# Down-weight staging: split raw load, new block layout, and weight scaling moved from GpSimd to ScalarE

A Trainium2 kernel in raw Bass, reviewed for correctness before it was run.

## The reference

~~~python
import numpy as np
import jax
import jax.numpy as jnp
def _softmax(x, axis=-1):
    return jax.nn.softmax(x, axis=axis)
def _gelu(x):
    return jax.nn.gelu(x, approximate=True)
def _silu(x):
    return jax.nn.silu(x)
def _sigmoid(x):
    return jax.nn.sigmoid(x)
def _layernorm(x, axis=-1, eps=1e-05):
    m = jnp.mean(x, axis=axis, keepdims=True)
    v = jnp.var(x, axis=axis, keepdims=True)
    return (x - m) / jnp.sqrt(v + eps)
def _scatter_add(tgt, idx, src, axis=0):
    return tgt.at[idx].add(src)
def _segment_sum(src, seg, n):
    return jax.ops.segment_sum(src, seg, n)
kernel_name = 'mk_recurrent_d1_jaxref_r2_9564ea'
def setup_inputs(seed: int=0):
    np.random.seed(seed)
    _w = jnp.asarray
    def _L0_attn_setup():
        import jax, jax.numpy as jnp
        import numpy as np
        D_MODEL = 1024
        N_HEADS = 16
        HEAD_DIM = D_MODEL // N_HEADS
        SCALE = HEAD_DIM ** (-0.5)
        key = jax.random.key(seed)
        ks = jax.random.split(key, 9)
        B, L, D = (4, 2048, D_MODEL)
        s = 1.0 / np.sqrt(D)
        inp = {'x': jax.random.normal(ks[0], (B, L, D), dtype=jnp.float32)}
        inp['Wq'] = jax.random.normal(ks[1], (D, D), dtype=jnp.float32) * s
        inp['bq'] = jnp.zeros((D,), dtype=jnp.float32)
        inp['Wk'] = jax.random.normal(ks[2], (D, D), dtype=jnp.float32) * s
        inp['bk'] = jnp.zeros((D,), dtype=jnp.float32)
        inp['Wv'] = jax.random.normal(ks[3], (D, D), dtype=jnp.float32) * s
        inp['bv'] = jnp.zeros((D,), dtype=jnp.float32)
        inp['Wo'] = jax.random.normal(ks[4], (D, D), dtype=jnp.float32) * s
        inp['bo'] = jnp.zeros((D,), dtype=jnp.float32)
        return inp
    _L0_attn_in = _L0_attn_setup()
    def _L0_ffn_setup():
        import jax, jax.numpy as jnp
        import numpy as np
        E = 8
        K = 2
        CAP = 256
        H = 1024
        F = 4096
        key = jax.random.key(seed)
        ks = jax.random.split(key, 6)
        inp = {'hidden_states': jax.random.normal(ks[0], (2, 512, H), jnp.float32), 'router_w': jax.random.normal(ks[1], (E, H), jnp.float32) * (0.01 / np.sqrt(H)), 'w1': jax.random.normal(ks[2], (F, H), jnp.float32) * (1.0 / np.sqrt(H)), 'b1': jax.random.normal(ks[3], (F,), jnp.float32) * 0.01, 'w2': jax.random.normal(ks[4], (H, F), jnp.float32) * (1.0 / np.sqrt(F)), 'b2': jax.random.normal(ks[5], (H,), jnp.float32) * 0.01}
        return inp
    _L0_ffn_in = _L0_ffn_setup()
    _d = {'L0_attn_x': _L0_attn_in['x'], 'L0_attn_Wq': _L0_attn_in['Wq'], 'L0_attn_bq': _L0_attn_in['bq'], 'L0_attn_Wk': _L0_attn_in['Wk'], 'L0_attn_bk': _L0_attn_in['bk'], 'L0_attn_Wv': _L0_attn_in['Wv'], 'L0_attn_bv': _L0_attn_in['bv'], 'L0_attn_Wo': _L0_attn_in['Wo'], 'L0_attn_bo': _L0_attn_in['bo'], 'L0_ffn_router_w': _L0_ffn_in['router_w'], 'L0_ffn_w1': _L0_ffn_in['w1'], 'L0_ffn_b1': _L0_ffn_in['b1'], 'L0_ffn_w2': _L0_ffn_in['w2'], 'L0_ffn_b2': _L0_ffn_in['b2']}
    _x0 = _d['L0_attn_x']
    _d['L0_attn_x'] = jax.random.normal(jax.random.fold_in(jax.random.key(seed), 1), (4, 1024, 1024), dtype=_x0.dtype)
    del _x0
    return _d
def reference(L0_attn_x, L0_attn_Wq, L0_attn_bq, L0_attn_Wk, L0_attn_bk, L0_attn_Wv, L0_attn_bv, L0_attn_Wo, L0_attn_bo, L0_ffn_router_w, L0_ffn_w1, L0_ffn_b1, L0_ffn_w2, L0_ffn_b2):
    def _L0_attn_ref(x, Wq, bq, Wk, bk, Wv, bv, Wo, bo):
        import jax, jax.numpy as jnp
        import numpy as np
        D_MODEL = 1024
        N_HEADS = 16
        HEAD_DIM = D_MODEL // N_HEADS
        SCALE = HEAD_DIM ** (-0.5)
        B, L, D = x.shape
        H, Hd = (N_HEADS, HEAD_DIM)
        q = jnp.einsum('bld,ed->ble', x, Wq) + bq
        k = jnp.einsum('bld,ed->ble', x, Wk) + bk
        v = jnp.einsum('bld,ed->ble', x, Wv) + bv
        phi_q = jax.nn.elu(q) + 1.0
        phi_k = jax.nn.elu(k) + 1.0
        phi_q = phi_q.reshape(B, L, H, Hd)
        phi_k = phi_k.reshape(B, L, H, Hd)
        v = v.reshape(B, L, H, Hd)
        kv_sum = jnp.cumsum(phi_k * v, axis=1)
        context = (phi_q * kv_sum).reshape(B, L, D) * SCALE
        return jnp.einsum('bld,ed->ble', context, Wo) + bo
    def _L0_ffn_ref(hidden_states, router_w, w1, b1, w2, b2):
        import jax, jax.numpy as jnp
        import numpy as np
        E = 8
        K = 2
        CAP = 256
        H = 1024
        F = 4096
        orig_shape = hidden_states.shape
        x = hidden_states.reshape(-1, H)
        N = x.shape[0]
        logits = x @ router_w.T
        probs = jax.nn.softmax(logits, axis=-1)
        top_p, top_i = jax.lax.top_k(probs, K)
        expert_flat = top_i.T.reshape(-1)
        probs_flat = top_p.T.reshape(-1)
        token_idx = jnp.tile(jnp.arange(N), K)
        onehot = (expert_flat[:, None] == jnp.arange(E)[None, :]).astype(jnp.int32)
        pos = jnp.take_along_axis(jnp.cumsum(onehot, axis=0), expert_flat[:, None], axis=1)[:, 0] - 1
        keep = pos < CAP
        dest = expert_flat * CAP + pos
        dest_m = jnp.where(keep, dest, E * CAP)
        buf = jnp.zeros((E * CAP, H), x.dtype).at[dest_m].set(x[token_idx], mode='drop')
        h = jax.nn.gelu(buf @ w1.T + b1, approximate=False) @ w2.T + b2
        gathered = jnp.where(keep[:, None], h[jnp.where(keep, dest, 0)], 0.0) * probs_flat[:, None]
        out = jnp.zeros_like(x).at[token_idx].add(gathered)
        return out.reshape(orig_shape)
    x = L0_attn_x
    xn = _layernorm(x, axis=-1)
    s = _L0_attn_ref(xn, L0_attn_Wq, L0_attn_bq, L0_attn_Wk, L0_attn_bk, L0_attn_Wv, L0_attn_bv, L0_attn_Wo, L0_attn_bo)
    g = _silu(_L0_ffn_ref(xn, L0_ffn_router_w, L0_ffn_w1, L0_ffn_b1, L0_ffn_w2, L0_ffn_b2))
    x = x + s * g
    return x
_drawn_inputs = setup_inputs
def setup_inputs(seed=0):
    import zlib
    import numpy as np
    out = dict(_drawn_inputs(seed))
    spreads = {'L0_attn_bq': (0.0, 0.432),
     'L0_attn_bk': (0.0, 0.333),
     'L0_attn_bv': (0.0, 0.1),
     'L0_attn_bo': (0.0, 2.0)}
    factors = {'L0_ffn_b1': 8.0, 'L0_ffn_b2': 8.0}
    for name, (base, spread) in spreads.items():
        noise = np.random.default_rng([zlib.crc32(name.encode()), seed]).standard_normal(out[name].shape)
        drawn = base * np.exp(spread * noise) if base else spread * noise
        out[name] = jnp.asarray(drawn.astype(out[name].dtype))
    for name, factor in factors.items():
        out[name] = (out[name] * factor).astype(out[name].dtype)
    return out
~~~

## The kernel before

This version passed the check below.

Parts that the change does not touch are left out, as marked.

~~~python
from contextlib import ExitStack
import numpy as np
import concourse.bass as bass
from concourse import mybir
F32 = mybir.dt.float32
F16 = mybir.dt.float16
I32 = mybir.dt.int32
U32 = mybir.dt.uint32
ALU = mybir.AluOpType
ACT = mybir.ActivationFunctionType
AX = mybir.AxisListType
ds = bass.ds
P = 128
TOKENS, D, F = 4096, 1024, 4096
SEQ = 1024
EXPERTS, TOPK, CAPACITY = 8, 2, 256
HEAD_DIM = 64
SCALE = HEAD_DIM ** -0.5
EPS = 1e-5
TILES = TOKENS // P
TOKEN_BLOCKS = TOKENS // 512
SEQ_TILES = SEQ // P
CH = D // P
SLOTS = EXPERTS * CAPACITY
SLOT_TILES = SLOTS // P
BLOCK = 512
BLOCKS = SLOTS // BLOCK
WIDE = SLOTS + P
NO_ROW = 8192
GF = 512
ATT_GROUPS, FFN_GROUPS = D // GF, F // GF
GROUPS = ATT_GROUPS + FFN_GROUPS
HALVES = 2
STEPS = HALVES * GROUPS
QUADS = 2 * STEPS
PAIRS = 4
HALF_TILES = SLOT_TILES // HALVES
XS, WS, KVS = 2.0 ** 5, 2.0 ** 8, 2.0 ** 4
WM, CS, HS = 2.0 ** 6, 1.0, 2.0 ** 2
HI, LO = 0, 1
PASSES = ((HI, HI), (HI, LO), (LO, HI))
UP = (1, 2, 6, 7, 5, 4, 3)
DOWN = (2, 1, 6, 5, 3, 7, 4)
A_OF = {1: "11", 2: "12", 3: "S4", 4: "22", 5: "S1", 6: "S2", 7: "S3"}
B_OF = {1: "11", 2: "21", 3: "22", 4: "T4", 5: "T1", 6: "T2", 7: "T3"}
A_NAMES = ("11", "12", "S2", "S1", "S4", "S3", "22")
UP_A = [A_OF[p] for p in UP]
DOWN_A = [A_OF[p] for p in DOWN]
C11, C12, C21, C22 = range(4)
DOWN_INTO = (C11, C11, C21, C22, C12, C22, C21)
DOWN_STARTS = (True, True, False, False, False, True, False)
# ... lines 52 to 64 left out
def build(nc, x, x_t, w_kv, router, w_up, w_down, b_k, b_v, b_q, b_o, b_1, b_2, out):
    kvs_dram = nc.dram_tensor("kvs_dram", (CH, P, WIDE), F32, kind="Internal").ap()
    s_dram = nc.dram_tensor("s_dram", (SLOT_TILES, P, D), F32, kind="Internal").ap()
    meta_dram = nc.dram_tensor("meta_dram", (SLOTS, 2), I32, kind="Internal").ap()
    xop_dram = nc.dram_tensor("xop_dram", (7, P, 2, 4, BLOCK), F16, kind="Internal").ap()
    up_dram = nc.dram_tensor("up_dram", (2 * GROUPS, 7, P, 2, BLOCK), F16, kind="Internal").ap()
    down_dram = nc.dram_tensor("down_dram", (GROUPS, 7, P, 2, 2, BLOCK), F16, kind="Internal").ap()
    x_tiles = x.rearrange("(t p) d -> t p d", p=P)
    win_dram = kvs_dram.rearrange("c p s -> p c s")
    with ExitStack() as ctx:
        def sb(name, shape, dt):
            return ctx.enter_context(nc.sbuf_tensor(name, shape, dt))
        def sem(name):
            return ctx.enter_context(nc.semaphore(name))
# ... lines 79 to 91 left out
        N_STAGE, N_RAW = 11, 4
        acc = arena[:, 0:8192].rearrange("p (t c e) -> p t c e", t=PAIRS, c=4)
        t_stage = arena[:, 0:8192].bitcast(F16).rearrange("p (i h c s) -> p i h c s", i=4, h=2, c=4)
        w_stage = arena[:, 8192:8192 + N_STAGE * BLOCK].rearrange("p (b n) -> p b n", b=N_STAGE)
        up_blocks = arena[:, 13824:13824 + 5 * BLOCK].bitcast(F16).rearrange("p (j h n) -> p j h n", j=5, h=2)
        g_ops = arena[:, 16384:16384 + 14 * BLOCK].bitcast(F16).rearrange("p (i c h s) -> p i c h s", i=7, c=2, h=2)
# ... lines 98 to 101 left out
        HOLE = BLOCK // 2
# ... lines 103 to 110 left out
        X_AT = {"11": (0, 0), "21": (4, 0), "22": (4, BLOCK), "T3": (0, 3 * BLOCK), "T1": (0, 2 * BLOCK),
                "T2": (4, 2 * BLOCK), "T4": (4, 3 * BLOCK)}
        X_NAMES = list(X_AT)
        def x_op(name):
            c, s = X_AT[name]
            return xnT[:, :, c:c + 4, s:s + BLOCK]
        def x_sum(half, s, b):
            if half:
                return t_stage[:, 2 * s + b]
            return x_op((("T1", "T3"), ("T4", "T2"))[s][b])
        def up_stage(k):
            at = 0 if k % 2 else 4
            sums = 10 if k % 2 else 8
            return {"11": at, "12": at + 1, "S4": at + 1, "22": at + 2, "21": at + 3, "S3": at + 3,
                    "S2": sums, "S1": sums}
        def up_raw_stage(k):
            at = 0 if k % 2 else 4
            return w_stage[:, at:at + N_RAW, :]
        DOWN_STAGE = {"T2": 0, "T1": 0, "11": 2, "22": 4, "12": 6, "T3": 6, "21": 8, "T4": 8}
        RAW = ("21", "11", "22", "12")
        def w_block(b):
            return w_stage[:, b, :]
        def w_pair(name):
            return w_stage[:, DOWN_STAGE[name]:DOWN_STAGE[name] + 2, :]
        G_STAGE = {"11": 0, "12": 1, "S4": 1, "22": 2, "21": 3, "S3": 3, "S2": 4, "S1": 5}
        def g_block(name):
            return g_stage[:, G_STAGE[name], :]
        def in_rows(a):
            return a.rearrange("p (r s) -> p r s", r=8)
        def in_halves(a):
            return a.rearrange("p (r s) -> p r s", r=2)
# ... lines 142 to 146 left out
        def table(at, name_dims, **dims):
            n = int(np.prod(list(dims.values())))
            at += 1024 * CH
            return xnT_f[:, at:at + n].rearrange(name_dims, **dims)
# ... lines 151 to 168 left out
        EARLY = TOKEN_BLOCKS - 2
# ... lines 170 to 207 left out
        bank = [ctx.enter_context(nc.psum_tensor(f"pair{i}", [P, 2 * BLOCK], F32)) for i in range(4)]
        def out_bank(i):
            return bank[i // 2][:, (i % 2) * BLOCK:(i % 2 + 1) * BLOCK]
        FIRST_PAIRS = (2, 3, 0, 1)
# ... lines 212 to 228 left out
        stats_ready, var_ready, var_eps, rstd_ready = (sem(n) for n in ("stats_ready", "var_ready", "var_eps", "rstd_ready"))
        kx_ready, kxhi_ready, kxlo_ready = sem("kx_ready"), sem("kxhi_ready"), sem("kxlo_ready")
        stage_done, stage_dve, stage_act = sem("stage_done"), sem("stage_dve"), sem("stage_act")
        proj_done, proj_read = sem("proj_done"), sem("proj_read")
        kexp_ready, phik_ready = sem("kexp_ready"), sem("phik_ready")
        kv_ready, kvhi_ready, kvlo_ready = sem("kv_ready"), sem("kvhi_ready"), sem("kvlo_ready")
        win_ready, win_stored = sem("win_ready"), sem("win_stored")
        tail_stored = sem("tail_stored")
        sums_done, sums_stored = sem("sums_done"), sem("sums_stored")
        xsum_done, xsum_hi, xsum_lo = sem("xsum_done"), sem("xsum_hi"), sem("xsum_lo")
        xraw_saved, xsum_saved = sem("xraw_saved"), sem("xsum_saved")
        x_loaded = [sem(f"x_loaded{j}") for j in range(7)]
        up_raw, down_raw = [sem(f"up_raw{u}") for u in range(2)], sem("down_raw")
        up_scaled, down_scaled = sem("up_scaled"), sem("down_scaled")
        up_sum, down_sum = sem("up_sum"), sem("down_sum")
        up_hi, down_hi = sem("up_hi"), sem("down_hi")
        up_w, down_w = [sem(f"up_w{j}") for j in range(7)], [sem(f"down_w{j}") for j in range(7)]
        up_saved, down_saved = [sem(f"up_saved{j}") for j in range(7)], [sem(f"down_saved{j}") for j in range(7)]
        up_done, copy_ready, quad_sum, hidden = sem("up_done"), sem("copy_ready"), sem("quad_sum"), sem("hidden")
        kvq_loaded = [sem(f"kvq_loaded{f}") for f in range(2)]
        phi_ready, ctx_ready = sem("phi_ready"), sem("ctx_ready")
        g_sum, g_hi, g_lo = sem("g_sum"), sem("g_hi"), sem("g_lo")
        down_done, down_added = sem("down_done"), sem("down_added")
        b2_loaded, bo_loaded, s_stored = sem("b2_loaded"), sem("bo_loaded"), sem("s_stored")
        copied = sem("copied")
# ... lines 254 to 257 left out
        INV_XW = 1.0 / (XS * WS)
        INV_XM = 1.0 / (XS * WM)
# ... lines 260 to 265 left out
        def made(k):
            return ("11", "22", "12", "S2", "S1", "S4", "S3") if in_line(k) else DOWN_A_ORDER
        DOWN_A_ORDER = tuple(DOWN_A)
        def made_count(k, name):
            return 7 * k + made(k).index(name) + 1
        def ended_before(k):
            return k - 1 if k % (2 * GROUPS) and (k % 2 == 0 or k % (2 * GROUPS) == 1) else None
        def f_chunk(k, name):
            w = k // 2 % GROUPS
            w = w if w < ATT_GROUPS else w - ATT_GROUPS
            return 4 * w + 2 * (name[1] == "2") + k % 2
        def slots(k, name):
            at = (k // (2 * GROUPS)) * 2 * BLOCK + (name[0] == "2") * BLOCK
            return slice(at, at + BLOCK)
        VALUES = ("11", "22", "12", "21")
# ... lines 281 to 296 left out
        def _(sp):
# ... lines 298 to 343 left out
                at = nc.s_assert_within(kept + n * P, 0, SLOTS)
                sp.wait_ge(tail_stored, 16 * n + 16)
                apart(sp)
                sp.dma_start(win_dram[:, :, ds(at, P)], window[0]).then_inc(tail_stored, 16)
            sp.wait_ge(tail_stored, 16 * tails + 16)
            sp.nop().then_inc(sums_stored, 1)
            for s, names in enumerate((("T1", "T3"), ("T4", "T2"))):
                sp.wait_ge(xsum_lo, 8 * s + 8)
                for b, name in enumerate(names):
                    sp.dma_start(xop_dram[X_NAMES.index(name)], t_stage[:, 2 * s + b]).then_inc(xsum_saved, 16)
            def load_up_raw(k):
                sp.dma_start(up_raw_stage(k), w_up[k]).then_inc(up_raw[k % 2], 16)
            def load_down_raw(n):
                sp.dma_start(w_stage[:, 2:10, :], w_down[n]).then_inc(down_raw, 16)
            def save_up(k, products=range(7)):
                for j in products:
                    sp.wait_ge(up_w[j], 16 * (k + 1))
                    sp.dma_start(up_dram[k, j], up_ring(j)).then_inc(up_saved[j], 16)
            def save_down(n, products):
                for j in products:
                    sp.wait_ge(down_w[j], 16 * (n + 1))
                    sp.dma_start(down_dram[n, j], down_ring[:, j]).then_inc(down_saved[j], 16)
            def copy_rows(n):
                rows = TOKENS // 16
                sp.dma_start(out.rearrange("(n a r) d -> n a (r d)", n=16, a=16)[n],
                             x.rearrange("(n a r) d -> n a (r d)", n=16, a=16)[n]).then_inc(copied, 16)
# ... lines 370 to 382 left out
                for j in range(7):
                    sp.wait_ge(down_done, 28 * (n - 1) + 4 * j + 4)
                    sp.dma_start(down_ring[:, j], down_dram[n - GROUPS, j]).then_inc(down_w[j], 16)
            def load_s(half, tiles):
                for i in tiles:
                    sp.dma_start(fs(i, half), s_dram[HALF_TILES * half + i]).then_inc(fs_loaded[i], 16)
            def load_b2(half):
                sp.wait_ge(ctx_ready, 16 * (half + 1))
                sp.dma_start(b2_row, b_2.rearrange("o (r s) -> o r s", r=4).to_broadcast((P, 4, HOLE))).then_inc(b2_loaded, 16)
            save_up(0)
            load_up_raw(2)
            save_up(1)
            save_up(2)
            load_down_raw(0)
            for n in range(GROUPS):
                save_down(n, range(4))
                if n < GROUPS - 1:
                    load_up_raw(2 * n + 3)
                save_down(n, range(4, 7))
                if n < GROUPS - 2:
                    load_up_raw(2 * n + 4)
                if n < GROUPS - 1:
                    if n >= 1:
                        copy_rows(2 * n - 2)
                        copy_rows(2 * n - 1)
                    save_up(2 * n + 3)
                    if n == ATT_GROUPS - 1:
                        save_s(n)
                        load_b2(0)
                    if n < GROUPS - 2:
                        save_up(2 * n + 4)
                    load_down_raw(n + 1)
                if n == GROUPS - 2:
                    for j in range(7):
                        sp.wait_ge(up_done, 7 * (2 * GROUPS - 1) + j + 1)
                        if j == 0:
                            sp.wait_ge(xsum_saved, 64)
                            sp.wait_ge(xraw_saved, 96)
                        name = B_OF[UP[j]]
# ... lines 422 to 436 left out
            for n in range(n0, STEPS):
                if n == n0:
                    load_up(2 * n + 2)
                if n < STEPS - 1:
# ... lines 441 to 445 left out
                    if n < STEPS - 2:
                        load_up(2 * n + 4)
                else:
                    sp.wait_ge(up_done, 7 * QUADS)
                    sp.wait_ge(s_stored, 128)
# ... lines 451 to 454 left out
        def _(pool):
# ... lines 456 to 495 left out
            nc.gpsimd.memset(kv_hl[:, :, :], 0.0).then_inc(kvlo_ready, 2)
            pool.wait_ge(tables_ready, 1)
            pairs = pool.value_load(loops_i[0:1, 0:1], min_val=1, max_val=TILES // 2)
            with pool.Fori(0, pairs) as g:
                for u in range(2):
                    reciprocal_deviation(u, 2 * g + u + 3)
            def chain_up(k, i):
                pool.wait_ge(up_sum, 4 * k + i)
            def sums_up(k):
                b = up_stage(k)
                pool.wait_ge(up_raw[k % 2], 16 * (k // 2 + 1))
                if k == 0:
                    nc.gpsimd.tensor_scalar(up_raw_stage(0), up_raw_stage(0), WM, None, ALU.mult).then_inc(up_scaled, 1)
                    pool.wait_ge(up_scaled, 1)
                nc.gpsimd.tensor_tensor(w_block(b["S3"]), w_block(b["11"]), w_block(b["21"]), ALU.subtract).then_inc(up_sum, 1)
                chain_up(k, 1)
                if k >= 2:
                    pool.wait_ge(up_w[UP_A.index("S1")], 16 * (k - 1))
                nc.gpsimd.tensor_tensor(w_block(b["S2"]), w_block(b["22"]), w_block(b["S3"]), ALU.subtract).then_inc(up_sum, 1)
            def sums_up_late(k):
                b = up_stage(k)
                chain_up(k, 2)
                pool.wait_ge(up_w[UP_A.index("12")], 16 * (k + 1))
                nc.gpsimd.tensor_tensor(w_block(b["S4"]), w_block(b["12"]), w_block(b["S2"]), ALU.subtract).then_inc(up_sum, 1)
                chain_up(k, 3)
                pool.wait_ge(up_w[UP_A.index("S2")], 16 * (k + 1))
                nc.gpsimd.tensor_tensor(w_block(b["S1"]), w_block(b["S2"]), w_block(b["11"]), ALU.add).then_inc(up_sum, 1)
            def low_up_first(j):
                pool.wait_ge(up_hi, j + 1)
                nc.gpsimd.tensor_tensor(up_ring(j)[:, LO, :], w_block(up_stage(0)[UP_A[j]]), up_ring(j)[:, HI, :],
                                        ALU.subtract).then_inc(up_w[j], 16)
            def low_down(n, j):
                name = B_OF[DOWN[j]]
                pool.wait_ge(down_hi, 7 * n + j + 1)
                nc.gpsimd.tensor_tensor(down_ring[:, j, :, LO, :], w_pair(name), down_ring[:, j, :, HI, :],
                                        ALU.subtract).then_inc(down_w[j], 16)
            def down(n):
                def chain(i):
                    pool.wait_ge(down_sum, 4 * n + i)
                pool.wait_ge(down_raw, 16 * (n + 1))
                for name in RAW:
                    nc.gpsimd.tensor_scalar(w_pair(name), w_pair(name), WM, None, ALU.mult).then_inc(down_scaled, 1)
                low_down(n, 0)
                pool.wait_ge(down_scaled, 4 * n + 4)
                nc.gpsimd.tensor_tensor(w_pair("T3"), w_pair("22"), w_pair("12"), ALU.subtract).then_inc(down_sum, 1)
                low_down(n, 1)
                chain(1)
                pool.wait_ge(up_w[UP_A.index("S4")], 16 * (2 * n + 2))
                nc.gpsimd.tensor_tensor(w_pair("T2"), w_pair("T3"), w_pair("11"), ALU.add).then_inc(down_sum, 1)
                low_down(n, 2)
                chain(2)
                nc.gpsimd.tensor_tensor(w_pair("T4"), w_pair("21"), w_pair("T2"), ALU.subtract).then_inc(down_sum, 1)
                chain(3)
                nc.gpsimd.tensor_tensor(w_pair("T1"), w_pair("22"), w_pair("T2"), ALU.subtract).then_inc(down_sum, 1)
                for j in range(3, 7):
                    low_down(n, j)
            def place_meta(tiles):
                for t in tiles:
                    pool.indirect_dma_start(
                        meta_dram, bass.IndirectOffsetOnAxis(ap=slot_i[:, t:t + 1].bitcast(U32), axis=0), meta[:, t, :],
                        None, bounds_check=SLOTS - 1, oob_is_err=False).then_inc(meta_stored, 16)
            def bias_s(half, i):
                pool.wait_ge(fs_loaded[i], 16 * (half + 1))
                nc.gpsimd.tensor_tensor(fs(i, half), fs(i, half), bo_row, ALU.add).then_inc(fs_biased, 1)
            def add_rows(half, i):
                st = HALF_TILES * half + i
                pool.wait_ge(fin_ready, st + 1)
                pool.indirect_dma_start(
                    out, bass.IndirectOffsetOnAxis(ap=meta_s[:, st, 0:1].bitcast(U32), axis=0), fs(i, half), None,
                    bounds_check=TOKENS - 1, oob_is_err=False, compute_op=ALU.add).then_inc(fin_stored[i], 16)
            sums_up(0)
# ... lines 567 to 603 left out
        def _(act):
            def high_wkv(q):
                act.wait_ge(wkv_loaded[q], 16)
                nc.scalar.activation(wkv[:, q, HI, :], kv_stage[q], ACT.Copy, scale=WS).then_inc(wkv_hi, 1)
            for b in range(TOKEN_BLOCKS):
                act.wait_ge(scores_done, b + 1)
                if b >= 2:
                    act.wait_ge(logits_done, b - 1)
                nc.scalar.activation(by_expert[b % 2][0:EXPERTS + 1, :], scores(b % 2), ACT.Copy).then_inc(scores_read, 1)
                if b < EARLY:
                    high_wkv(b)
            for u in range(2):
                act.wait_ge(kx_ready, u + 1)
                nc.scalar.activation(x_hl[u][:, HI, :], x_in[u], ACT.Copy, scale=XS).then_inc(kxhi_ready, 1)
            for q in range(EARLY, CH + EARLY):
                high_wkv(q)
            def copy(dst, src):
                return nc.scalar.activation(dst, src, ACT.Copy)
            act.wait_ge(tables_ready, 1)
            for s in (0, 2):
# ... lines 624 to 628 left out
            with act.Fori(0, pairs) as g:
                for u in range(2):
# ... lines 631 to 645 left out
                    act.wait_ge(kx_ready, t + 3)
                    nc.scalar.activation(x_hl[u][:, HI, :], x_in[u], ACT.Copy, scale=XS).then_inc(kxhi_ready, 1)
                    for half in range(2):
                        act.wait_ge(kv_ready, 2 + 2 * t + half + 1)
                        e = slice(half * BLOCK, (half + 1) * BLOCK)
                        nc.scalar.activation(kv_hl[:, HI, e], v_raw[:, e], ACT.Copy, scale=KVS).then_inc(kvhi_ready, 1)
            act.wait_ge(biases_loaded, 32)
            def high_x_sum(i):
                half, s, c, b = 1 - i // 16, i % 16 // 8, i % 8 // 2, i % 2
                act.wait_ge(xsum_done, i + 1)
                nc.scalar.activation(x_sum(half, s, b)[:, HI, c, :], out_bank(2 * c + b), ACT.Copy).then_inc(xsum_hi, 1)
            def high_up(k, j):
                name = UP_A[j]
                if name in ("11", "12", "22"):
                    if k == 0:
                        act.wait_ge(up_scaled, 1)
                    else:
                        act.wait_ge(up_raw[k % 2], 16 * (k // 2 + 1))
                else:
                    act.wait_ge(up_sum, 4 * k + ("S3", "S2", "S4", "S1").index(name) + 1)
                if k:
                    act.wait_ge(up_done, 7 * (k - 1) + j + 1)
                    act.wait_ge(up_saved[j], 16 * k)
                nc.scalar.activation(up_ring(j)[:, HI, :], w_block(up_stage(k)[name]), ACT.Copy,
                                     scale=WM if k else 1.0).then_inc(up_hi, 1)
            def high_down(n, j):
                name = B_OF[DOWN[j]]
                if name in ("11", "21", "22"):
                    act.wait_ge(down_scaled, 4 * n + RAW.index(name) + 1)
                else:
                    act.wait_ge(down_sum, 4 * n + ("T3", "T2", "T4", "T1").index(name) + 1)
                if n:
                    act.wait_ge(down_done, 28 * (n - 1) + 4 * j + 4)
                    act.wait_ge(down_saved[j], 16 * n)
                else:
                    act.wait_ge(sums_stored, 1)
                nc.scalar.activation(down_ring[:, j, :, HI, :], w_pair(name), ACT.Copy).then_inc(down_hi, 1)
            def keep_product(k, i, dst, j):
                act.wait_ge(up_done, 7 * k + j + 1)
                src = chain_bank(k)
                nc.scalar.activation(dst, in_rows(src), ACT.Copy).then_inc(copy_ready, 1)
            def keep_p1(k):
                if k:
# ... lines 689 to 708 left out
            def value(k, i):
                name = VALUES[i]
                if name == "21":
# ... lines 712 to 714 left out
                    src = chain_bank(k)
                else:
                    act.wait_ge(quad_sum, 4 * k + {"11": 1, "22": 3, "12": 4}[name])
                    src = g_block(name)
                col = f_chunk(k, name)
                if is_attention(k // 2):
# ... lines 721 to 726 left out
                    if i:
                        act.wait_ge(phi_ready, a)
                    nc.scalar.activation(copy_a, in_rows(src), ACT.Exp, bias=bq_c[:, col:col + 1], scale=INV_XM)
                    nc.scalar.activation(g_block(name), src, ACT.Relu, bias=bq_c[:, col:col + 1], scale=INV_XM)\
                      .then_inc(hidden, 1)
                    if i in (1, 2):
                        load_kvq(k, i + 1)
                else:
                    nc.scalar.activation(g_block(name), src, ACT.Gelu, bias=b1_c[:, col:col + 1], scale=INV_XM)\
                      .then_inc(hidden, 1)
            def high_g(k, name):
# ... lines 738 to 740 left out
                elif is_attention(n):
                    act.wait_ge(ctx_ready, 4 * attention_quad(k) + VALUES.index(name) + 1)
                else:
                    act.wait_ge(hidden, 4 * k + VALUES.index(name) + 1)
                if n:
                    act.wait_ge(down_done, 28 * n if in_line(k) else 28 * (n - 1) + 4 * DOWN_A.index(name) + 4)
                nc.scalar.activation(g_ops[:, A_NAMES.index(name), k % 2, HI, :], g_block(name), ACT.Copy,
                                     scale=CS if is_attention(n) else HS).then_inc(g_hi, 1)
            def gate(half, i):
                st = HALF_TILES * half + i
                act.wait_ge(meta_loaded, 16)
                act.wait_ge(down_added, 14 * (GROUPS * (half + 1) - 1) + (14 if i >= PAIRS else 10))
                row = acc[:, i % PAIRS, 2 * (i // PAIRS):2 * (i // PAIRS) + 2, :].rearrange("p c e -> p (c e)")
                nc.scalar.activation(row, row, ACT.Silu, scale=meta_s[:, st, 1:2].bitcast(F32)).then_inc(gate_ready, 1)
            act.wait_ge(xsum_done, 1)
            act.dma_start(up_raw_stage(0), w_up[0]).then_inc(up_raw[0], 16)
            act.dma_start(up_raw_stage(1), w_up[1]).then_inc(up_raw[1], 16)
            for name in ("11", "21", "22"):
                c, s = X_AT[name]
                for h in (HI, LO):
                    act.dma_start(xop_dram[X_NAMES.index(name), :, h], xnT[:, h, c:c + 4, s + 2 * BLOCK:s + 3 * BLOCK])\
                       .then_inc(xraw_saved, 16)
            for i in range(16):
                high_x_sum(i)
            act.wait_ge(xraw_saved, 96)
            for i in range(16, 32):
                high_x_sum(i)
                if i >= 20 and i % 2 == 0 and i < 30:
                    high_up(0, (i - 20) // 2)
            act.wait_ge(scaled, 1)
            nc.scalar.activation(logits[:, :, :], logits[:, :, :], ACT.Exp)
            nc.scalar.activation(prob[:, :, :], prob[:, :, :], ACT.Exp).then_inc(probs_ready, 1)
            act.wait_ge(xsum_lo, 32)
            for j in (5, 6):
                high_up(0, j)
            def quad(k):
                half, e = k // (2 * GROUPS), ended_before(k)
                n = k // 2
                ups = half == 0 and (k == 0 or k % 2 == 1 and k < 2 * GROUPS - 1)
                downs = half == 0 and (k % 2 == 0 and k >= 2 or k == 2 * GROUPS - 1)
                m = n if k == 2 * GROUPS - 1 else n - 1
                if e is not None:
                    high_g(e, "S2")
                keep_p1(k)
                if e is not None:
                    for name in ("S1", "S4", "S3"):
                        high_g(e, name)
                if ups:
                    high_up(k + 1, 0)
                if half and k == 2 * GROUPS:
                    for i in range(PAIRS, HALF_TILES):
                        gate(0, i)
                value(k, 0)
                if ups:
                    high_up(k + 1, 1)
                keep_p16(k)
                if ups:
                    high_up(k + 1, 2)
                if in_line(k):
                    high_g(k, "11")
                if ups:
                    high_up(k + 1, 3)
                keep_p165(k)
                if downs:
                    high_down(m, 0)
                value(k, 1)
                if ups:
                    high_up(k + 1, 4)
                if downs:
                    high_down(m, 1)
                if in_line(k):
                    high_g(k, "22")
                value(k, 2)
                if ups:
                    high_up(k + 1, 5)
                value(k, 3)
                if in_line(k):
                    high_g(k, "12")
                if ups:
                    high_up(k + 1, 6)
            def down(n):
                half = n // GROUPS
                last = n % GROUPS == GROUPS - 1
                k = 2 * n + 2
                downs = half == 0
                ups = half == 0 and not last
                if last:
# ... lines 828 to 830 left out
                for j in range(7):
                    if downs:
                        for i in ((2,), (3,), (4, 5), (6,), (), (), ())[j]:
                            high_down(n, i)
                    if not last:
                        high_g(k, DOWN_A[j])
# ... lines 837 to 842 left out
            for half in range(HALVES):
                n0 = half * GROUPS
                if half == 0:
                    quad(2 * n0)
                else:
                    quad(2 * n0)
                quad(2 * n0 + 1)
# ... lines 850 to 858 left out
        def _(dve):
# ... lines 860 to 867 left out
            dve.wait_ge(sums_w_done, 1)
            own.link(nc.vector.tensor_scalar(rw_sum[:, :], bank[3][:, 0:EXPERTS], -1.0 / D, None, ALU.mult))
            def stats_x(u, n, loaded):
                dve.wait_ge(kx_loaded[u], loaded)
# ... lines 872 to 926 left out
            for e in range(EXPERTS):
                ins = nc.vector.tensor_scalar(place[:, 1, e, :], place[:, 1, e, :], running[:, 0, e, TILES - 1:TILES],
                                              None, ALU.add)
            own.link(ins)
            own.link(nc.vector.scalar_tensor_tensor(flat4(place), flat4(place), float(CAPACITY), flat4(chosen),
# ... lines 932 to 945 left out
            own.link(nc.vector.scalar_tensor_tensor(rank_kept[:, 0:TILES], rank[:, 0:TILES], 1.0, kept,
                                                    ALU.add, ALU.mult))
            own.link(nc.vector.tensor_scalar(rank_kept[:, 0:TILES], rank_kept[:, 0:TILES], -1.0, None, ALU.add))
            def kept_columns(u, col):
                return nc.vector.tensor_scalar(select[u][:, 1, :], iota[:, :], rank_kept[:, ds(col, 1)], None,
                                               ALU.is_equal)
            kept_columns(0, 0).then_inc(select_ready, 1)
# ... lines 953 to 959 left out
            own.link(nc.vector.scalar_tensor_tensor(start, start, -float(NO_ROW), kept, ALU.add, ALU.mult))
            own.link(nc.vector.tensor_scalar(start, start, float(NO_ROW), None, ALU.add))
            nc.vector.tensor_copy(slot_i[:, :], start)
            last_tile, count = small[:, 5, :], small[:, 6, :]
# ... lines 964 to 991 left out
            def sums(u, t, n):
# ... lines 993 to 1002 left out
                dve.wait_ge(stage_dve, 3 * t + 3)
                nc.vector.tensor_scalar(carry[:, :], w[:, :, P - 1], go_on[:, ds(t, 1)], None, ALU.mult)\
                  .then_inc(win_ready, 1)
            with dve.Fori(0, pairs) as g:
                for u in range(2):
# ... lines 1008 to 1023 left out
                    kept_columns(u, t + 2)
                    nc.vector.tensor_scalar(upto[u][:, :], iota[:, :], rank[:, ds(t, 1)], None, ALU.is_ge)
                    for half in range(2):
                        dve.wait_ge(kexp_ready, 2 * t + half + 1)
# ... lines 1028 to 1074 left out
            def low_up(k, j):
                dve.wait_ge(up_hi, 7 * k + j + 1)
                nc.vector.scalar_tensor_tensor(up_ring(j)[:, LO, :], w_block(up_stage(k)[UP_A[j]]), WM,
                                               up_ring(j)[:, HI, :], ALU.mult, ALU.subtract).then_inc(up_w[j], 16)
            def c11(k):
# ... lines 1080 to 1129 left out
            def add_down(n, j, h):
# ... lines 1131 to 1148 left out
                else:
                    dve.wait_ge(down_added, 14 * n + 2 * j + h - 1)
                    scale = 1.0 / ((CS if is_attention(n) else HS) * WM)
                    ins = nc.vector.scalar_tensor_tensor(to, src, scale, to, ALU.mult, ALU.add)
                ins.then_inc(down_added, 1)
            def result(half, i):
# ... lines 1155 to 1159 left out
            def quad(k):
                half, e = k // (2 * GROUPS), ended_before(k)
                ups = half == 0 and (k == 0 or k % 2 == 1 and k < 2 * GROUPS - 1)
                if e is not None:
                    s3(e)
                    s2(e)
# ... lines 1166 to 1169 left out
                c11(k)
                if e is not None:
                    low_g(e, "S4")
                    low_g(e, "S3")
# ... lines 1174 to 1203 left out
            def down(n):
# ... lines 1205 to 1208 left out
                if last:
# ... lines 1210 to 1214 left out
                    for name in ("S2", "S1", "S4", "S3"):
                        low_g(e, name)
                else:
                    s3(k)
                    s2(k)
# ... lines 1220 to 1251 left out
        def _(pe):
# ... lines 1253 to 1349 left out
            for half in (1, 0):
                def x_raw(name, h, c):
                    cc, at = (0 if name[0] == "1" else 4) + c, 2 * BLOCK * half + (BLOCK if name[1] == "2" else 0)
                    return xnT[:, h, cc, at:at + BLOCK]
                for s in range(2):
                    for c in range(4):
                        for b in range(2):
# ... lines 1357 to 1360 left out
                            for m, (name, plus) in enumerate(terms):
                                for h in (HI, LO):
                                    ins = mm(out_bank(2 * c + b), (ident if plus else nident)[:, :], x_raw(name, h, c),
                                             start=(s == 0 and m == 0 and h == HI),
                                             stop=(m == len(terms) - 1 and h == LO), skip_group_check=True)
# ... lines 1366 to 1426 left out
                        quad(2 * n + 3)
def kernel(L0_attn_x, L0_attn_Wq, L0_attn_bq, L0_attn_Wk, L0_attn_bk, L0_attn_Wv, L0_attn_bv, L0_attn_Wo,
           L0_attn_bo, L0_ffn_router_w, L0_ffn_w1, L0_ffn_b1, L0_ffn_w2, L0_ffn_b2):
    import concourse.bacc as bacc
    from concourse.bass_utils import run_bass_kernel_spmd
    def rows_in(w):
        return np.asarray(w).T.reshape(-1, P, w.shape[0])
    def up_weights(w):
        a = rows_in(w).reshape(2, 4, P, -1, 2, 2, P).transpose(3, 5, 4, 0, 2, 1, 6).reshape(-1, 2, 2, P, BLOCK)
        return np.stack([a[:, 0, 0], a[:, 0, 1], a[:, 1, 1], a[:, 1, 0]], axis=2)
    def down_weights(w):
        b = rows_in(w).reshape(-1, 2, 2, P, 2, BLOCK)
        return np.concatenate([b[:, 0, :, :, 0], b[:, 1, :, :, 1], b[:, 0, :, :, 1], b[:, 1, :, :, 0]], axis=1)\
            .transpose(0, 2, 1, 3)
    def columns(b):
        return np.asarray(b).reshape(-1, P).T
    arrays = {
        "x": np.asarray(L0_attn_x).reshape(TOKENS, D),
        "x_t": np.asarray(L0_attn_x).reshape(TOKEN_BLOCKS, BLOCK, CH, P).transpose(0, 3, 2, 1),
        "w_kv": np.concatenate([rows_in(L0_attn_Wk), rows_in(L0_attn_Wv)]),
        "router": rows_in(L0_ffn_router_w).transpose(1, 0, 2),
        "w_up": np.concatenate([up_weights(L0_attn_Wq), up_weights(L0_ffn_w1)]),
        "w_down": np.concatenate([down_weights(L0_attn_Wo), down_weights(L0_ffn_w2)]),
        "b_k": np.asarray(L0_attn_bk).reshape(1, D), "b_v": np.asarray(L0_attn_bv).reshape(1, D),
        "b_q": columns(L0_attn_bq), "b_o": np.asarray(L0_attn_bo).reshape(1, D),
        "b_1": columns(L0_ffn_b1), "b_2": np.asarray(L0_ffn_b2).reshape(1, D),
    }
    arrays = {n: np.ascontiguousarray(a) for n, a in arrays.items()}
    nc = bacc.Bacc("TRN2", target_bir_lowering=False, num_devices=1)
    args = [nc.dram_tensor(n, a.shape, F32, kind="ExternalInput").ap() for n, a in arrays.items()]
    out = nc.dram_tensor("out", (TOKENS, D), F32, kind="ExternalOutput").ap()
# ... lines 1458 to 1461 left out
~~~

## The change

The change takes the multiply by WM off the GpSimd queue: ScalarE now scales the raw down weights in `scale_down`, and the first raw up block as well. The "21" pair of each down group, which the first product needs, gets its own earlier DMA, `load_down_first`, with its own semaphore, so `high_down(m, 0)` can start before the other three pairs arrive. The staging blocks and the host packing are reordered to 21, 11, 22, 12, and both transfers are contiguous.

~~~diff
--- before.py
+++ after.py
@@ -125,9 +125,9 @@
                     "S2": sums, "S1": sums}
         def up_raw_stage(k):
             at = 0 if k % 2 else 4
             return w_stage[:, at:at + N_RAW, :]
-        DOWN_STAGE = {"T2": 0, "T1": 0, "11": 2, "22": 4, "12": 6, "T3": 6, "21": 8, "T4": 8}
+        DOWN_STAGE = {"T2": 0, "T1": 0, "21": 2, "T4": 2, "11": 4, "22": 6, "12": 8, "T3": 8}
         RAW = ("21", "11", "22", "12")
         def w_block(b):
             return w_stage[:, b, :]
         def w_pair(name):
@@ -237,9 +237,9 @@
         sums_done, sums_stored = sem("sums_done"), sem("sums_stored")
         xsum_done, xsum_hi, xsum_lo = sem("xsum_done"), sem("xsum_hi"), sem("xsum_lo")
         xraw_saved, xsum_saved = sem("xraw_saved"), sem("xsum_saved")
         x_loaded = [sem(f"x_loaded{j}") for j in range(7)]
-        up_raw, down_raw = [sem(f"up_raw{u}") for u in range(2)], sem("down_raw")
+        up_raw, down_raw = [sem(f"up_raw{u}") for u in range(2)], [sem(f"down_raw{u}") for u in range(2)]
         up_scaled, down_scaled = sem("up_scaled"), sem("down_scaled")
         up_sum, down_sum = sem("up_sum"), sem("down_sum")
         up_hi, down_hi = sem("up_hi"), sem("down_hi")
         up_w, down_w = [sem(f"up_w{j}") for j in range(7)], [sem(f"down_w{j}") for j in range(7)]
@@ -352,10 +352,12 @@
                 for b, name in enumerate(names):
                     sp.dma_start(xop_dram[X_NAMES.index(name)], t_stage[:, 2 * s + b]).then_inc(xsum_saved, 16)
             def load_up_raw(k):
                 sp.dma_start(up_raw_stage(k), w_up[k]).then_inc(up_raw[k % 2], 16)
+            def load_down_first(n):
+                sp.dma_start(w_stage[:, 2:4, :], w_down[n, :, 0:2]).then_inc(down_raw[0], 16)
             def load_down_raw(n):
-                sp.dma_start(w_stage[:, 2:10, :], w_down[n]).then_inc(down_raw, 16)
+                sp.dma_start(w_stage[:, 4:10, :], w_down[n, :, 2:8]).then_inc(down_raw[1], 16)
             def save_up(k, products=range(7)):
                 for j in products:
                     sp.wait_ge(up_w[j], 16 * (k + 1))
                     sp.dma_start(up_dram[k, j], up_ring(j)).then_inc(up_saved[j], 16)
@@ -391,8 +393,9 @@
                 sp.dma_start(b2_row, b_2.rearrange("o (r s) -> o r s", r=4).to_broadcast((P, 4, HOLE))).then_inc(b2_loaded, 16)
             save_up(0)
             load_up_raw(2)
             save_up(1)
+            load_down_first(0)
             save_up(2)
             load_down_raw(0)
             for n in range(GROUPS):
                 save_down(n, range(4))
@@ -405,8 +408,9 @@
                     if n >= 1:
                         copy_rows(2 * n - 2)
                         copy_rows(2 * n - 1)
                     save_up(2 * n + 3)
+                    load_down_first(n + 1)
                     if n == ATT_GROUPS - 1:
                         save_s(n)
                         load_b2(0)
                     if n < GROUPS - 2:
@@ -504,9 +508,8 @@
             def sums_up(k):
                 b = up_stage(k)
                 pool.wait_ge(up_raw[k % 2], 16 * (k // 2 + 1))
                 if k == 0:
-                    nc.gpsimd.tensor_scalar(up_raw_stage(0), up_raw_stage(0), WM, None, ALU.mult).then_inc(up_scaled, 1)
                     pool.wait_ge(up_scaled, 1)
                 nc.gpsimd.tensor_tensor(w_block(b["S3"]), w_block(b["11"]), w_block(b["21"]), ALU.subtract).then_inc(up_sum, 1)
                 chain_up(k, 1)
                 if k >= 2:
@@ -531,11 +534,8 @@
                                         ALU.subtract).then_inc(down_w[j], 16)
             def down(n):
                 def chain(i):
                     pool.wait_ge(down_sum, 4 * n + i)
-                pool.wait_ge(down_raw, 16 * (n + 1))
-                for name in RAW:
-                    nc.gpsimd.tensor_scalar(w_pair(name), w_pair(name), WM, None, ALU.mult).then_inc(down_scaled, 1)
                 low_down(n, 0)
                 pool.wait_ge(down_scaled, 4 * n + 4)
                 nc.gpsimd.tensor_tensor(w_pair("T3"), w_pair("22"), w_pair("12"), ALU.subtract).then_inc(down_sum, 1)
                 low_down(n, 1)
@@ -667,8 +667,13 @@
                     act.wait_ge(up_done, 7 * (k - 1) + j + 1)
                     act.wait_ge(up_saved[j], 16 * k)
                 nc.scalar.activation(up_ring(j)[:, HI, :], w_block(up_stage(k)[name]), ACT.Copy,
                                      scale=WM if k else 1.0).then_inc(up_hi, 1)
+            def scale_down(n, names):
+                for name in names:
+                    u = 0 if name == RAW[0] else 1
+                    act.wait_ge(down_raw[u], 16 * (n + 1))
+                    nc.scalar.activation(w_pair(name), w_pair(name), ACT.Copy, scale=WM).then_inc(down_scaled, 1)
             def high_down(n, j):
                 name = B_OF[DOWN[j]]
                 if name in ("11", "21", "22"):
                     act.wait_ge(down_scaled, 4 * n + RAW.index(name) + 1)
@@ -759,8 +764,10 @@
                 c, s = X_AT[name]
                 for h in (HI, LO):
                     act.dma_start(xop_dram[X_NAMES.index(name), :, h], xnT[:, h, c:c + 4, s + 2 * BLOCK:s + 3 * BLOCK])\
                        .then_inc(xraw_saved, 16)
+            act.wait_ge(up_raw[0], 16)
+            nc.scalar.activation(up_raw_stage(0), up_raw_stage(0), ACT.Copy, scale=WM).then_inc(up_scaled, 1)
             for i in range(16):
                 high_x_sum(i)
             act.wait_ge(xraw_saved, 96)
             for i in range(16, 32):
@@ -793,22 +800,26 @@
                 value(k, 0)
                 if ups:
                     high_up(k + 1, 1)
                 keep_p16(k)
+                if downs:
+                    scale_down(m, ("21",))
+                    high_down(m, 0)
                 if ups:
                     high_up(k + 1, 2)
                 if in_line(k):
                     high_g(k, "11")
                 if ups:
                     high_up(k + 1, 3)
                 keep_p165(k)
                 if downs:
-                    high_down(m, 0)
+                    scale_down(m, ("11",))
+                    high_down(m, 1)
                 value(k, 1)
                 if ups:
                     high_up(k + 1, 4)
                 if downs:
-                    high_down(m, 1)
+                    scale_down(m, ("22", "12"))
                 if in_line(k):
                     high_g(k, "22")
                 value(k, 2)
                 if ups:
@@ -1435,9 +1446,9 @@
         a = rows_in(w).reshape(2, 4, P, -1, 2, 2, P).transpose(3, 5, 4, 0, 2, 1, 6).reshape(-1, 2, 2, P, BLOCK)
         return np.stack([a[:, 0, 0], a[:, 0, 1], a[:, 1, 1], a[:, 1, 0]], axis=2)
     def down_weights(w):
         b = rows_in(w).reshape(-1, 2, 2, P, 2, BLOCK)
-        return np.concatenate([b[:, 0, :, :, 0], b[:, 1, :, :, 1], b[:, 0, :, :, 1], b[:, 1, :, :, 0]], axis=1)\
+        return np.concatenate([b[:, 1, :, :, 0], b[:, 0, :, :, 0], b[:, 1, :, :, 1], b[:, 0, :, :, 1]], axis=1)\
             .transpose(0, 2, 1, 3)
     def columns(b):
         return np.asarray(b).reshape(-1, P).T
     arrays = {
~~~

## The check

The check is the build for the chip, then a run in the instruction-level simulator with its race detector on. The run must end, and the outputs must be finite and agree with the reference within bounds. The ways it can end:

A. it passes
B. a data race: two accesses to the same memory (SBUF, PSUM or DRAM) that nothing orders, a PSUM bank conflict among them
C. a semaphore race: a wait that different increments can meet, or an increment or clear that is not ordered with a wait and can change what the wait sees
D. deadlock or hang: instructions wait on each other for ever, whether the build finds the cycle, the simulator stops, or the run times out
E. NaN or inf turns up in an output or on the way
F. wrong values: finite, but they differ from the reference by more than the check allows
G. a read of memory that was never written or still holds another tile's data, or an access out of bounds
H. the build refuses the kernel: no space, an operand or instruction that the hardware rules do not allow, or a check of the builder such as low-precision accumulation
I. the chip stops the program with an error

## The review, before the run

**Host packing and shapes: safe.** `down_weights` now concatenates 21, 11, 22, 12. `w_down[n, :, 0:2]` lands in blocks 2-3 ("21") and `w_down[n, :, 2:8]` in blocks 4-9 ("11" 4, "22" 6, "12" 8). `DOWN_STAGE` agrees.

**Numerics: safe.** WM is 64, so an fp32 `ACT.Copy` with `scale=WM` is exact, as the GpSimd multiply was.

**First up block: safe.** ScalarE waits `up_raw[0]` for 16, scales blocks 4-7 and raises `up_scaled` once. GpSimd in `sums_up(0)` and `high_up(0, ...)` both wait for that 1.

**down_raw counts: safe.** Each of the two semaphores gets 16 per group, and `scale_down` waits `16 * (n + 1)`. The next group's load follows `save_up(2n+3)`, which depends on ScalarE work issued after those waits.

**down_scaled counts: safe.** There are four increments per group in `RAW` order: 21, then 11, then 22 and 12. `high_down` waits index + 1, and T3 on GpSimd waits `4 * n + 4`. The dropped `down_raw` wait on GpSimd is implied by `down_hi` and `down_scaled`.

**Early load against up k=2n+1: safe.** `load_down_first` overwrites blocks 2-3 ("22", "21"/"S3" of an odd k) only after `save_up` of that k has waited on all seven `up_w`. By then every high, low and sum read is done.

**Deadlock: none found.** `scale_down(0, ("21",))` in `quad(2)` needs `save_up(1)`. The "11" scale needs `save_up(2)`, whose highs are issued in `quad(1)`. `high_down(m, 0)` moves earlier but, beyond its own `down_scaled`, needs only the preceding group's `down_done` and `down_saved` (for m = 0, `sums_stored`).

**Reuse of blocks 2-3 by the next odd up load: least trusted.** `up_raw_stage(k)` for odd k is still blocks 0-3. SP still does `save_down(n, range(4))`, then `load_up_raw(2 * n + 3)`. That load has no wait of its own, so only `down_w[0..3]` protect blocks 0-3.

By `DOWN`, j = 0..6 are 21, 11, T2, T1, 22, T3, T4. Under the old layout, blocks 0-1 were T2/T1 and blocks 2-3 were "11". All of these are finished at j=3, so the early reload was sound. T4 lived in blocks 8-9.

Under the new layout `"21": 2, "T4": 2` puts T4 in blocks 2-3. T4 is product j=6, the last one.

Take n=0. GpSimd writes T4 and T1, then runs `low_down(0, 3)`, which brings `down_w[3]` to 16. SP passes `save_down(0, range(4))` and issues `load_up_raw(3)` into blocks 0-3. Two reads of T4 are still to come:
- ScalarE `high_down(0, 6)`, which `down(n)` issues at its fourth step, after products 4 and 5;
- GpSimd `low_down(0, 6)`, after lows 4 and 5.

Neither read precedes anything SP waits for before this DMA. SP waits for `down_w[6]` only in `save_down(n, range(4, 7))`, after the load has been issued. The DMA write of blocks 2-3 is therefore not ordered after either T4 read. This recurs for every n below GROUPS - 1.

If the read loses, T4 becomes raw up weights and the output is wrong, but the race detector should report the conflict first. One escape from a race verdict on this pair remains. If the elided lines of `down(n)` put a `high_up(2n+3, ...)` before `high_down(n, 6)`, its `up_raw[1]` wait would order the overwrite before the read, and the failure of this pair would be plain wrong values. The schedule packs the downs into the first four steps, but that alone does not rule it out.

The sound form keeps T4 out of blocks 0-3.

Chances: A 3%, B 85%, C 2%, D 2%, E 1%, F 5%, G 1%, H 1%, I 0%.

Forecast: B

## The result

The version failed with a data race.

~~~text
RaceCondition: Single-core race (core 0)
WRITE(arena) without proper synchronization with prior op READ(arena) which is Pool instruction #105, but this WRITE is only synchronized with Pool instructions through #102.
Prior Instruction I-1389 :  PL TensorTensor out=[dt.float16@arena_set+66048:[[67584, 128], [1024, 2], [1, 512]]] in=[dt.float32@arena_set+9216:[[33792, 128], [1, 1024]], dt.float16@arena_set+65536:[[67584, 128], [1024, 2], [1, 512]]] op=AluOpType.subtract  update:S[down_w6]+=16
Current Instruction I-1391 :  PL TensorTensor wait:S[up_raw1]>=32 out=[dt.float32@arena_set+9728:[[33792, 128], [1, 512]]] in=[dt.float32@arena_set+8192:[[33792, 128], [1, 512]], dt.float32@arena_set+9728:[[33792, 128], [1, 512]]] op=AluOpType.subtract  update:S[up_sum]++1
~~~

## The repair

A later version passed the same check. Against the failing version:

~~~diff
--- before.py
+++ after.py
@@ -120,19 +120,19 @@
             return x_op((("T1", "T3"), ("T4", "T2"))[s][b])
         def up_stage(k):
             at = 0 if k % 2 else 4
             sums = 10 if k % 2 else 8
             return {"11": at, "12": at + 1, "S4": at + 1, "22": at + 2, "21": at + 3, "S3": at + 3,
                     "S2": sums, "S1": sums}
         def up_raw_stage(k):
             at = 0 if k % 2 else 4
             return w_stage[:, at:at + N_RAW, :]
-        DOWN_STAGE = {"T2": 0, "T1": 0, "21": 2, "T4": 2, "11": 4, "22": 6, "12": 8, "T3": 8}
+        DOWN_STAGE = {"T2": 0, "T1": 0, "21": 2, "11": 4, "T4": 4, "22": 6, "12": 8, "T3": 8}
         RAW = ("21", "11", "22", "12")
         def w_block(b):
             return w_stage[:, b, :]
         def w_pair(name):
             return w_stage[:, DOWN_STAGE[name]:DOWN_STAGE[name] + 2, :]
         G_STAGE = {"11": 0, "12": 1, "S4": 1, "22": 2, "21": 3, "S3": 3, "S2": 4, "S1": 5}
         def g_block(name):
             return g_stage[:, G_STAGE[name], :]
         def in_rows(a):
@@ -538,18 +538,19 @@
                 low_down(n, 0)
                 pool.wait_ge(down_scaled, 4 * n + 4)
                 nc.gpsimd.tensor_tensor(w_pair("T3"), w_pair("22"), w_pair("12"), ALU.subtract).then_inc(down_sum, 1)
                 low_down(n, 1)
                 chain(1)
                 pool.wait_ge(up_w[UP_A.index("S4")], 16 * (2 * n + 2))
                 nc.gpsimd.tensor_tensor(w_pair("T2"), w_pair("T3"), w_pair("11"), ALU.add).then_inc(down_sum, 1)
                 low_down(n, 2)
                 chain(2)
+                pool.wait_ge(down_w[1], 16 * (n + 1))
                 nc.gpsimd.tensor_tensor(w_pair("T4"), w_pair("21"), w_pair("T2"), ALU.subtract).then_inc(down_sum, 1)
                 chain(3)
                 nc.gpsimd.tensor_tensor(w_pair("T1"), w_pair("22"), w_pair("T2"), ALU.subtract).then_inc(down_sum, 1)
                 for j in range(3, 7):
                     low_down(n, j)
             def place_meta(tiles):
                 for t in tiles:
                     pool.indirect_dma_start(
                         meta_dram, bass.IndirectOffsetOnAxis(ap=slot_i[:, t:t + 1].bitcast(U32), axis=0), meta[:, t, :],
~~~

## Which parts matter

Each of these was run through the same check:

- only the part of the repair at lines 129 to 129 (from `DOWN_STAGE = {"T2": 0, "T1": 0, "21": 2, "T4": 2, "11": 4, "22": 6, "1`) of the failing version: passed the check
- only the part of the repair at lines 547 to 547 (from `nc.gpsimd.tensor_tensor(w_pair("T4"), w_pair("21"), w_pair("T2"), ALU.`) of the failing version: failed with a data race, as before

## Why

**Fault.** The cause is `"T4": 2` in the new `DOWN_STAGE`, together with a refill of blocks 0-3 that the change left as it was. T4 used to share blocks 8-9 with "21". When "21" moved to block 2, T4 moved with it. T4 is the operand of the last product (`DOWN` ends in 4, j = 6). SP still runs `save_down(n, range(4))` and then `load_up_raw(2 * n + 3)`, which writes blocks 0-3. That load has no wait of its own, so of group n's down lows it follows only `down_w[0..3]`. Before the change, the only down operands in blocks 0-3 were T2, T1 and "11", all finished by j = 3.

**Message by arithmetic.** `w_stage` begins at arena column 8192 and a block is 512 wide.

- The prior read at 9216, 1024 wide, is blocks 2-3, which is T4. With `update:S[down_w6]+=16` it is `low_down(n, 6)`.
- The current instruction reads 8192 (block 0, "11") and 9728 (block 3, "21") and writes 9728. That is the S3 line of `sums_up` for an odd k. Its wait, `S[up_raw1]>=32`, is `16 * (k // 2 + 1)`, so k = 3. The load it waits for is `load_up_raw(2 * n + 3)` with n = 0.

S3 therefore overwrites the second half of T4. Its latest link back to the down lows is `down_w[3]`, then SP, then the DMA, then `up_raw1`. The loop `for j in range(3, 7): low_down(n, j)` issues four Pool subtracts with only waits between them. If waits are not counted and the last is #105, the first (j = 3) is #102, which is exactly how far the tool says the write is synchronised.

**Repair.** The run of parts decides: the `DOWN_STAGE` line alone passed, and the added wait alone failed as before. With `"T4": 4`, the next writer of T4's blocks in the overlapped stream is the even load `load_up_raw(2 * n + 4)`, or `load_down_raw(n + 1)` for n = GROUPS - 2. SP issues either one after `save_down(n, range(4, 7))`, so after `down_w[6]`. `low_down(n, 6)` itself waited for the matching `down_hi`, so ScalarE's read of T4 is covered too. Of the down operands, blocks 2-3 then hold only "21", last read by the T4 sum. `chain(3)`, T1 and `low_down(n, 3)` put that read before `down_w[3]`. The line cures the missing order; it does not merely silence the check.

T4 now overwrites "11". The readers of the scaled "11" are `high_down(n, 1)`, `low_down(n, 1)` and the T2 sum. The T4 sum already follows `chain(2)`, which is T2's completion, and T2 comes after `low_down(n, 1)` on the same queue. That explains why `pool.wait_ge(down_w[1], 16 * (n + 1))` is not needed for the pass. It only states that order outright.

**Unrelated.** The move of scaling to ScalarE, the split `down_raw` and the host packing are unchanged by the repair and are in the variant that passed.

**Not settled.** The SP load writes the same T4 bytes, yet the tool named the later Pool write. The output does not show why. The run stopped there, so no run shows whether values would also have been wrong.

## On a chip

Yes, harm is possible: SP can issue the 1 MiB load of raw up weights once `down_w[3]` is reached, and nothing in the code stops it landing on T4 before ScalarE or GpSimd has read it, which would spoil product 6 with no error. The exact pair the tool named is probably harmless by itself, because the Trainium skill's GPSIMD Engine Reference has each core take instructions in order on its own partitions, and both instructions are elementwise.

## The review in hindsight

The review was right in letter and cause. The deciding step was listing `DOWN` by j beside the new layout: "T4 is product j=6, the last one", while "only `down_w[0..3]` protect blocks 0-3". It also named the cure that passed alone: keep T4 out of blocks 0-3.

The gap that the tool message shows is the pair. It gave the DMA write against the T4 reads, and the tool reported GpSimd's S3 write in `sums_up(3)` against `low_down(0, 6)`. `sums_up` writes S3 in place into block 3 for odd k (`"S3": at + 3`), and its only wait there is `up_raw`, so this second writer was readable beforehand. It inherits the same short chain through `down_w[3]`.

## What to carry to other kernels

When a staging layout is permuted, list for each block the last reader on each engine and the writers that come next, then check that what each of those writers waits on is raised after all of those readers have finished. A refill that waits for only some of the products fixes which operands may live in its blocks. Follow derived operands that share a slot with a raw one: moving the raw one may move them too, and they may be read much later.
